# Gated cross-attention with query-axis softmax, then a top-2 expert layer

A Trainium2 kernel in Tile, and a series of changes to it. Each change is traced through the code, then its result is given.

For each of eight batches the generator `prep` normalises `x`, projects Q, K and V, splits Q and K into high and low parts through the `kst` tiles, and stores them to the DRAM tiles `qd` and `kd`. `load_heads` brings four head groups back into `kt` tiles and the four fixed buffers `qzs`. The main loop walks batch, head group and key tile: TensorE makes scores three half-items ahead, VectorE and ScalarE take the softmax over queries, and `emit_av` accumulates the weighted values two items behind. `step` interleaves `prep`, `post_hg` and `post` with this loop; they share one PSUM slot of tag `misc`, and `pe` keeps TensorE in the order in which the code emits. A second phase reads the routed slot list in blocks of 256 rows, applies each block's expert, and accumulates into `out` by indirect DMA.

## The reference

~~~python
import numpy as np
import jax
import jax.numpy as jnp
def _softmax(x, axis=-1):
    return jax.nn.softmax(x, axis=axis)
def _gelu(x):
    return jax.nn.gelu(x, approximate=True)
def _silu(x):
    return jax.nn.silu(x)
def _sigmoid(x):
    return jax.nn.sigmoid(x)
def _layernorm(x, axis=-1, eps=1e-05):
    m = jnp.mean(x, axis=axis, keepdims=True)
    v = jnp.var(x, axis=axis, keepdims=True)
    return (x - m) / jnp.sqrt(v + eps)
def _scatter_add(tgt, idx, src, axis=0):
    return tgt.at[idx].add(src)
def _segment_sum(src, seg, n):
    return jax.ops.segment_sum(src, seg, n)
kernel_name = 'mk_flamingo_gated_d1_seqx_r4_e39b7e'
def setup_inputs(seed: int=0):
    np.random.seed(seed)
    _w = jnp.asarray
    def _rec_inputs():
        import jax
        import jax.numpy as jnp
        _rk = jax.random.key(seed)
        x = -0.000929 + 1 * jax.random.normal(jax.random.fold_in(_rk, 1), (8, 512, 256), jnp.float32)
        _lenS = 512 - jax.random.randint(jax.random.fold_in(_rk, 7), (8,), 0, max(1, 512 // 4) + 1, jnp.int32)
        _lenS2 = 1601 - jax.random.randint(jax.random.fold_in(_rk, 8), (8,), 0, max(1, 1601 // 4) + 1, jnp.int32)
        _ctx_1024P = jax.random.normal(jax.random.fold_in(_rk, 11), (8, 16, 256), jnp.float32)
        _ctx_1024c = jax.random.dirichlet(jax.random.fold_in(_rk, 511), 0.3 * jnp.ones((16,), jnp.float32), (8, 1601))
        _ctx_1024t = jnp.einsum('bsk,bkd->bsd', _ctx_1024c, _ctx_1024P)
        _ctx_1024t = _ctx_1024t * jax.lax.rsqrt(jnp.mean(jnp.square(_ctx_1024t)) + 1e-12) * 0.953939
        ctx_1024 = -1.52775e-05 + 0.999936 * (_ctx_1024t + 0.3 * jax.random.normal(jax.random.fold_in(_rk, 611), (8, 1601, 256), jnp.float32))
        _g = jax.random.normal(jax.random.fold_in(_rk, 9001), (2, 1), jnp.float32)
        _g = jnp.sign(_g) * jnp.maximum(jnp.abs(_g), 1.0) + (_g == 0) * 1.0
        g_xattn = _g[0]
        g_ffn = _g[1]
        return (x, ctx_1024, g_xattn, g_ffn)
    x, ctx_1024, g_xattn, g_ffn = _rec_inputs()
    def _L0_xattn_setup():
        import jax, jax.numpy as jnp
        import numpy as np
        B, N, L, D, H = (8, 128, 1024, 256, 16)
        key = jax.random.key(seed)
        ks = jax.random.split(key, 7)
        s = 1.0 / np.sqrt(D)
        return {'q': jax.random.normal(ks[0], (B, N, D), dtype=jnp.float32), 'k': jax.random.normal(ks[1], (B, L, D), dtype=jnp.float32), 'v': jax.random.normal(ks[2], (B, L, D), dtype=jnp.float32), 'Wq': jax.random.normal(ks[3], (D, D), dtype=jnp.float32) * s, 'Wk': jax.random.normal(ks[4], (D, D), dtype=jnp.float32) * s, 'Wv': jax.random.normal(ks[5], (D, D), dtype=jnp.float32) * s, 'Wo': jax.random.normal(ks[6], (D, D), dtype=jnp.float32) * s}
    _L0_xattn_all = _L0_xattn_setup()
    _L0_xattn_in = {k: v for k, v in _L0_xattn_all.items() if k in ('Wq', 'Wk', 'Wv', 'Wo')}
    del _L0_xattn_all
    def _L0_ffn_setup():
        import jax, jax.numpy as jnp
        import numpy as np
        N_EXPERTS = 8
        TOP_K = 2
        key = jax.random.key(seed)
        k1, k2, k3, k4 = jax.random.split(key, 4)
        B, T, C, H, E = (2, 512, 256, 1024, N_EXPERTS)
        x = jax.random.normal(k1, (B, T, C), dtype=jnp.float32)
        router_w = jax.random.normal(k2, (E, C), dtype=jnp.float32) * 0.02
        w1 = jax.random.normal(k3, (E, C, H), dtype=jnp.float32) * (1.0 / np.sqrt(C))
        w2 = jax.random.normal(k4, (E, H, C), dtype=jnp.float32) * (1.0 / np.sqrt(H))
        return {'x': x, 'router_w': router_w, 'w1': w1, 'w2': w2}
    _L0_ffn_all = _L0_ffn_setup()
    _L0_ffn_in = {k: v for k, v in _L0_ffn_all.items() if k in ('router_w', 'w1', 'w2')}
    del _L0_ffn_all
    return {'x': x, 'ctx_1024': ctx_1024, 'g_xattn': g_xattn, 'g_ffn': g_ffn, 'L0_xattn_Wq': _L0_xattn_in['Wq'], 'L0_xattn_Wk': _L0_xattn_in['Wk'], 'L0_xattn_Wv': _L0_xattn_in['Wv'], 'L0_xattn_Wo': _L0_xattn_in['Wo'], 'L0_ffn_router_w': _L0_ffn_in['router_w'], 'L0_ffn_w1': _L0_ffn_in['w1'], 'L0_ffn_w2': _L0_ffn_in['w2']}
def reference(x, ctx_1024, g_xattn, g_ffn, L0_xattn_Wq, L0_xattn_Wk, L0_xattn_Wv, L0_xattn_Wo, L0_ffn_router_w, L0_ffn_w1, L0_ffn_w2):
    import jax
    import jax.numpy as jnp
    def _L0_xattn_ref(q, k, v, Wq, Wk, Wv, Wo):
        import jax, jax.numpy as jnp
        import numpy as np
        B, N, L, D, H = (8, 128, 1024, 256, 16)
        Bq, Nq, Dm = q.shape
        Lk = k.shape[1]
        Hh = H
        Dh = Dm // Hh
        scale = Dm ** (-0.5)
        qh = (q @ Wq.T).reshape(Bq, Nq, Hh, Dh).transpose(0, 2, 1, 3)
        kh = (k @ Wk.T).reshape(Bq, Lk, Hh, Dh).transpose(0, 2, 1, 3)
        vh = (v @ Wv.T).reshape(Bq, Lk, Hh, Dh).transpose(0, 2, 1, 3)
        attn = jnp.einsum('bhnc,bhlc->bhnl', qh * scale, kh)
        attn = jax.nn.softmax(attn, axis=2)
        attn = attn / jnp.sum(attn, axis=-1, keepdims=True)
        out = jnp.einsum('bhnl,bhlc->bhnc', attn, vh)
        out = out.transpose(0, 2, 1, 3).reshape(Bq, Nq, Dm)
        return out @ Wo.T
    def _L0_ffn_ref(x, router_w, w1, w2):
        import jax, jax.numpy as jnp
        import numpy as np
        N_EXPERTS = 8
        TOP_K = 2
        B, T, C = x.shape
        E = N_EXPERTS
        xf = x.reshape(-1, C)
        logits = jnp.einsum('nc,ec->ne', xf, router_w)
        probs = jax.nn.softmax(logits, axis=-1)
        top_w, top_i = jax.lax.top_k(probs, TOP_K)
        top_w = top_w / jnp.sum(top_w, axis=-1, keepdims=True)
        comb = jnp.einsum('nk,nke->ne', top_w, jax.nn.one_hot(top_i, E, dtype=xf.dtype))
        h = jax.nn.gelu(jnp.einsum('nc,ech->enh', xf, w1), approximate=False)
        y = jnp.einsum('enh,ehc->enc', h, w2)
        out = jnp.einsum('ne,enc->nc', comb, y)
        return out.reshape(B, T, C)
    x = x + jnp.tanh(g_xattn[0]) * _L0_xattn_ref(_layernorm(x, axis=-1), ctx_1024, ctx_1024, L0_xattn_Wq, L0_xattn_Wk, L0_xattn_Wv, L0_xattn_Wo)
    x = x + jnp.tanh(g_ffn[0]) * _L0_ffn_ref(_layernorm(x, axis=-1), L0_ffn_router_w, L0_ffn_w1, L0_ffn_w2)
    return x
_drawn_inputs = setup_inputs
def setup_inputs(seed=0):
    import zlib
    import numpy as np
    out = dict(_drawn_inputs(seed))
    spreads = {}
    factors = {}
    for name, (base, spread) in spreads.items():
        noise = np.random.default_rng([zlib.crc32(name.encode()), seed]).standard_normal(out[name].shape)
        drawn = base * np.exp(spread * noise) if base else spread * noise
        out[name] = jnp.asarray(drawn.astype(out[name].dtype))
    for name, factor in factors.items():
        out[name] = (out[name] * factor).astype(out[name].dtype)
    return out
~~~

## The kernel

This version passes the check below.

~~~python
from contextlib import ExitStack
import concourse.bass as bass
import concourse.tile as tile
from concourse import mybir
from concourse._compat import with_exitstack
F32 = mybir.dt.float32
F32R = mybir.dt.float32r
I32 = mybir.dt.int32
U32 = mybir.dt.uint32
AF = mybir.ActivationFunctionType
ALU = mybir.AluOpType
AX = mybir.AxisListType
PS = bass.MemoryType.PSUM
DR = bass.MemoryType.DRAM
N, D, L, H, DH = 512, 256, 1601, 16, 16
E, HID = 8, 1024
NLT = 13
CH = [(0, 384), (384, 384), (768, 384), (1152, 449)]
LAG = 2
AHEAD = 3
BLK = 256
EPS = 1e-5
@with_exitstack
def gated_xattn_moe(ctx: ExitStack, tc, x, ctxT, g1, g2, wqT, wkT, wvT, woT, rwT, w1, w2, cmat, crow, out):
    nc = tc.nc
    B = x.shape[0]
    T = B * N
    CAP = T
    NROW = E * CAP + BLK
    NBLK = (2 * T + E * (BLK - 1)) // BLK
    def pe(ins):
        tc.keep_in_program_order(ins)
    xnt = nc.dram_tensor("xn_table", (T + 128, D), F32).ap()
    lst = nc.dram_tensor("slot_list", (NROW, 2), I32).ap()
    const = ctx.enter_context(tc.tile_pool(name="const", bufs=1))
    ident = const.tile([128, 128], F32, name="ident")
    nc.sync.dma_start(out=ident, in_=cmat[0])
    upper = const.tile([128, 128], F32, name="upper")
    nc.sync.dma_start(out=upper, in_=cmat[1])
    ones = const.tile([128, 128], F32, name="ones")
    nc.gpsimd.memset(ones, 1.0)
    rows = const.tile([128, 3, 64], F32, name="rows")
    nc.sync.dma_start(out=rows, in_=crow)
    iota8 = rows[:, 0, 0:E]
    ebase = rows[:, 1, 0:E]
    iotab = rows[:, 2, 0:NBLK]
    pidf = rows[:, 0, 63:64]
    mhalf = const.tile([128, 4], F32, name="mhalf")
    nc.gpsimd.memset(mhalf, -0.5)
    tg = const.tile([128, 2], F32, name="tg")
    nc.sync.dma_start(out=tg[:, 0:1], in_=g1.rearrange("(a b) -> a b", a=1).to_broadcast([128, 1]))
    nc.sync.dma_start(out=tg[:, 1:2], in_=g2.rearrange("(a b) -> a b", a=1).to_broadcast([128, 1]))
    nc.scalar.activation(tg, tg, AF.Tanh)
    cum = const.tile([128, E], F32, name="cum")
    nc.gpsimd.memset(cum, 0.0)
    actx = ExitStack()
    w = actx.enter_context(tc.tile_pool(name="w", bufs=1))
    ws = {}
    for nm, src in (("q", wqT), ("k", wkT), ("v", wvT), ("o", woT)):
        t = w.tile([128, 2, D], F32, name="w" + nm)
        nc.sync.dma_start(out=t, in_=src.rearrange("(k p) f -> p k f", p=128))
        ws[nm] = t
    rw = w.tile([128, 2, E], F32, name="rw")
    nc.sync.dma_start(out=rw, in_=rwT.rearrange("(k p) e -> p k e", p=128))
    li = w.tile([128, NROW // 128, 2], I32, name="li")
    nc.gpsimd.memset(li.rearrange("p a c -> p (a c)"), 0)
    nc.vector.tensor_scalar(li[:, :, 0], li[:, :, 0], pidf, float(T), ALU.add, ALU.add)
    nc.sync.dma_start(out=lst.rearrange("(a p) c -> p a c", p=128), in_=li)
    z = w.tile([128, D], F32, name="z")
    nc.gpsimd.memset(z, 0.0)
    nc.sync.dma_start(out=xnt[T:T + 128, :], in_=z)
    nc.sync.dma_start(out=out[T:T + 128, :], in_=z)
    NQ = 4
    qzs = []
    for i in range(NQ):
        t = w.tile([128, 4, N], F32R, name=f"qz{i}")
        nc.vector.memset(t.rearrange("p a n -> p (a n)").bitcast(F32), 0.0)
        qzs.append(t)
    vxs = []
    for i in range(2):
        t = w.tile([128, NLT, H, DH + 1], F32, name=f"vx{i}")
        nc.gpsimd.memset(t[:, :, :, DH], 1.0)
        vxs.append(t)
    NV = LAG + 2
    vps = []
    for i in range(NV):
        t = w.tile([128, 4, 32], F32, name=f"vp{i}")
        nc.gpsimd.memset(t.rearrange("p a n -> p (a n)"), 0.0)
        vps.append(t)
    dpool = actx.enter_context(tc.tile_pool(name="dscr", bufs=2, space=DR))
    cpool = actx.enter_context(tc.tile_pool(name="ctx", bufs=3))
    kstp = actx.enter_context(tc.tile_pool(name="kst", bufs=3))
    ktp = actx.enter_context(tc.tile_pool(name="kt", bufs=4))
    xp = actx.enter_context(tc.tile_pool(name="xp", bufs=1))
    sm = actx.enter_context(tc.tile_pool(name="sm", bufs=4))
    ep = actx.enter_context(tc.tile_pool(name="ep", bufs=LAG + 1))
    sps = actx.enter_context(tc.tile_pool(name="sps", bufs=3, space=PS))
    avp = actx.enter_context(tc.tile_pool(name="avp", bufs=1, space=PS))
    mps = actx.enter_context(tc.tile_pool(name="mps", bufs=1, space=PS))
    KT, QZ, XT = {}, {}, {}
    def misc(name):
        t = mps.tile([128, 512], F32, name=name, tag="misc")
        return t
    def layernorm(src, dst, nm):
        st = sm.tile([128, 4, 6], F32, name="st" + nm, tag="st", bufs=2)
        mv = sm.tile([128, 4, 2], F32, name="mv" + nm, tag="mv", bufs=2)
        for t in range(4):
            nc.vector.bn_stats(st[:, t, :], src[:, t, :])
            nc.vector.bn_aggr(mv[:, t, :], st[:, t, :])
        rs = sm.tile([128, 4], F32, name="rs" + nm, tag="rs", bufs=2)
        nm_ = sm.tile([128, 4], F32, name="nm" + nm, tag="nmn", bufs=2)
        nc.gpsimd.tensor_scalar(rs, mv[:, :, 1], EPS, None, ALU.add)
        nc.gpsimd.tensor_tensor(rs, rs, mhalf, ALU.pow)
        nc.gpsimd.tensor_scalar(nm_, mv[:, :, 0], -1.0, None, ALU.mult)
        for t in range(4):
            nc.gpsimd.tensor_scalar(dst[:, t, :], src[:, t, :], nm_[:, t:t + 1], rs[:, t:t + 1], ALU.add, ALU.mult)
    def transposed(src, dst, k, nm):
        ps = misc(nm)
        for t in range(4):
            pe(nc.tensor.transpose(ps[:, 128 * t:128 * t + 128], src[:, t, 128 * k:128 * k + 128], ident))
        nc.vector.tensor_copy(dst[:, k, :], ps)
    def prep(b):
        xt = xp.tile([128, 4, D], F32, name=f"x{b}", tag="x", bufs=2)
        nc.sync.dma_start(out=xt, in_=x[b].rearrange("(t p) d -> p t d", p=128))
        XT[b] = xt
        cts = []
        for c, (o, n) in enumerate(CH):
            ct = cpool.tile([128, 2, 449], F32, name=f"ct{b}_{c}", tag="ct")
            nc.sync.dma_start(out=ct[:, :, 0:n], in_=ctxT[b].rearrange("(k p) l -> p k l", p=128)[:, :, o:o + n])
            cts.append(ct)
            if c == 2:
                break
        xn = xp.tile([128, 4, D], F32, name=f"xn{b}", tag="xn")
        layernorm(xt, xn, f"a{b}")
        yield
        xnT = xp.tile([128, 2, N], F32, name=f"xnT{b}", tag="xnT")
        for k in range(2):
            transposed(xn, xnT, k, f"tp{b}_{k}")
            yield
        qd = dpool.tile([2, D, N], F32, name=f"qd{b}", tag="qd")
        for m in range(2):
            ps = misc(f"qp{b}_{m}")
            for k in range(2):
                pe(nc.tensor.matmul(ps, ws["q"][:, k, 128 * m:128 * m + 128], xnT[:, k, :], start=k == 0, stop=k == 1))
            qs = kstp.tile([128, 2, N], F32R, name=f"qs{b}_{m}", tag="kst")
            nc.scalar.activation(qs[:, 0, :], ps, AF.Copy, scale=-1.0 / 16.0)
            nc.vector.scalar_tensor_tensor(qs[:, 1, :], ps, -1.0 / 16.0, qs[:, 0, :].bitcast(F32), ALU.mult, ALU.subtract)
            nc.sync.dma_start(out=qd[:, 128 * m:128 * m + 128, :].rearrange("a p n -> p a n"), in_=qs.bitcast(F32))
            yield
        kd = dpool.tile([2, D, L], F32, name=f"kd{b}", tag="kd")
        vx = vxs[b % 2]
        for c, (o, n) in enumerate(CH):
            if c == 3:
                ct = cpool.tile([128, 2, 449], F32, name=f"ct{b}_{c}", tag="ct")
                nc.sync.dma_start(out=ct[:, :, 0:n], in_=ctxT[b].rearrange("(k p) l -> p k l", p=128)[:, :, o:o + n])
                cts.append(ct)
            ct = cts[c]
            for m in range(2):
                ps = misc(f"kp{b}_{c}_{m}")
                for k in range(2):
                    pe(nc.tensor.matmul(ps[:, 0:n], ws["k"][:, k, 128 * m:128 * m + 128], ct[:, k, 0:n], start=k == 0, stop=k == 1))
                ks = kstp.tile([128, 2, N], F32R, name=f"ks{b}_{c}_{m}", tag="kst")
                nc.scalar.copy(ks[:, 0, 0:n], ps[:, 0:n])
                nc.vector.tensor_tensor(ks[:, 1, 0:n], ps[:, 0:n], ks[:, 0, 0:n].bitcast(F32), ALU.subtract)
                nc.sync.dma_start(out=kd[:, 128 * m:128 * m + 128, o:o + n].rearrange("a p l -> p a l"), in_=ks[:, :, 0:n].bitcast(F32))
                yield
            lts = list(range(o // 128, o // 128 + 3)) + ([12] if c == 3 else [])
            for g in range(0, len(lts), 2):
                sub = lts[g:g + 2]
                ps = misc(f"vq{b}_{c}_{g}")
                for i, lt in enumerate(sub):
                    r = min(128, L - 128 * lt)
                    lo = 128 * lt - o
                    for k in range(2):
                        pe(nc.tensor.matmul(ps[0:r, 256 * i:256 * i + 256], ct[:, k, lo:lo + r], ws["v"][:, k, :], start=k == 0, stop=k == 1))
                rr = [min(128, L - 128 * lt) for lt in sub]
                if len(set(rr)) == 1:
                    nc.vector.tensor_copy(vx[0:rr[0], sub[0]:sub[0] + len(sub), :, 0:DH],
                                          ps[0:rr[0], 0:256 * len(sub)].rearrange("p (s h d) -> p s h d", s=len(sub), d=DH))
                else:
                    for i, lt in enumerate(sub):
                        nc.vector.tensor_copy(vx[0:rr[i], lt, :, 0:DH], ps[0:rr[i], 256 * i:256 * i + 256].rearrange("p (h d) -> p h d", d=DH))
                yield
        SRC[b] = (kd, qd)
    SRC = {}
    loaded = set()
    s_done = set()
    def load_heads():
        for b in SRC:
            for hg in range(4):
                if (b, hg) in loaded or (b > 0 and (b - 1, hg) not in s_done):
                    continue
                loaded.add((b, hg))
                kd, qd = SRC[b]
                kt = ktp.tile([128, 2, L], F32R, name=f"kt{b}_{hg}", tag="kt")
                qz = qzs[hg]
                for par in range(2):
                    for r in range(4):
                        p0 = 64 * par + 16 * r
                        s = kd[r // 2, 64 * hg:64 * hg + 64, :].rearrange("(p a d) l -> a d p l", p=2, a=2)[par]
                        nc.sync.dma_start(out=kt[p0:p0 + 16, :, :].bitcast(F32), in_=s)
                        s = qd[r % 2, 64 * hg:64 * hg + 64, :].rearrange("(p a d) n -> a d p n", p=2, a=2)[par]
                        nc.sync.dma_start(out=qz[p0:p0 + 16].rearrange("q (p a) n -> q a p n", a=2)[:, par].bitcast(F32), in_=s)
                KT[b, hg] = kt
                QZ[b, hg] = qz
                if b > 0:
                    return
    AN = {}
    def post_hg(b, hg, avs):
        if hg == 0:
            an = xp.tile([128, 4, D], F32, name=f"an{b}", tag="an")
            AN[b] = an
        ps = misc(f"avt{b}_{hg}")
        for t in range(4):
            pe(nc.tensor.transpose(ps[:, 128 * t:128 * t + 128], avs[:, 128 * t:128 * t + 128], ident))
        v = ps.rearrange("p (t j c) -> p t j c", t=4, j=4)
        rd = sm.tile([128, 4, 4], F32, name=f"rd{b}_{hg}", tag="rd", bufs=2)
        nc.vector.reciprocal(rd, v[:, :, :, DH])
        nc.vector.tensor_tensor(AN[b][:, :, 64 * hg:64 * hg + 64].rearrange("p t (j d) -> p t j d", d=DH), v[:, :, :, 0:DH],
                                rd.unsqueeze(3).to_broadcast([128, 4, 4, DH]), ALU.mult)
        yield
        if hg == 3:
            yield from post(b)
    def post(b):
        an, xt = AN[b], XT[b]
        anT = xp.tile([128, 2, N], F32, name=f"anT{b}", tag="xnT2")
        for k in range(2):
            transposed(an, anT, k, f"at{b}_{k}")
            yield
        x1 = xp.tile([128, 4, D], F32, name=f"x1{b}", tag="x1")
        for g in range(2):
            ps = misc(f"op{b}_{g}")
            for i in range(2):
                t = 2 * g + i
                for k in range(2):
                    pe(nc.tensor.matmul(ps[:, 256 * i:256 * i + 256], anT[:, k, 128 * t:128 * t + 128], ws["o"][:, k, :], start=k == 0, stop=k == 1))
            nc.vector.scalar_tensor_tensor(x1[:, 2 * g:2 * g + 2, :].rearrange("p a d -> p (a d)"), ps, tg[:, 0:1],
                                           xt[:, 2 * g:2 * g + 2, :].rearrange("p a d -> p (a d)"), ALU.mult, ALU.add)
            yield
        nc.sync.dma_start(out=out[N * b:N * b + N, :].rearrange("(t p) d -> p t d", p=128), in_=x1)
        xn = xp.tile([128, 4, D], F32, name=f"xm{b}", tag="an")
        layernorm(x1, xn, f"f{b}")
        nc.sync.dma_start(out=xnt[N * b:N * b + N, :].rearrange("(t p) d -> p t d", p=128), in_=xn)
        yield
        xnT = xp.tile([128, 2, N], F32, name=f"xmT{b}", tag="xnT2")
        for k in range(2):
            transposed(xn, xnT, k, f"xt{b}_{k}")
            yield
        ps = misc(f"lg{b}")
        for t in range(4):
            for k in range(2):
                pe(nc.tensor.matmul(ps[:, E * t:E * t + E], xnT[:, k, 128 * t:128 * t + 128], rw[:, k, :], start=k == 0, stop=k == 1))
        lg = sm.tile([128, 4, E], F32, name=f"lgs{b}", tag="lg", bufs=2)
        nc.vector.tensor_copy(lg.rearrange("p t e -> p (t e)"), ps[:, 0:4 * E])
        yield
        mx = sm.tile([128, 4, 8], F32, name=f"mx{b}", tag="mx", bufs=2)
        ix = sm.tile([128, 4, 8], U32, name=f"ix{b}", tag="ix", bufs=2)
        for t in range(4):
            nc.vector.max(mx[:, t, :], lg[:, t, :])
            nc.vector.max_index(ix[:, t, :], mx[:, t, :], lg[:, t, :])
        ixf = sm.tile([128, 2, 4], F32, name=f"ixf{b}", tag="ixf", bufs=2)
        nc.vector.tensor_copy(ixf, ix[:, :, 0:2].rearrange("p t k -> p k t"))
        oh = sm.tile([128, 2, 4, E], F32, name=f"oh{b}", tag="oh", bufs=2)
        for k in range(2):
            nc.vector.tensor_tensor(oh[:, k], iota8.unsqueeze(1).to_broadcast([128, 4, E]),
                                    ixf[:, k, :].unsqueeze(2).to_broadcast([128, 4, E]), ALU.is_equal)
        ms = sm.tile([128, 4, E], F32, name=f"ms{b}", tag="ms", bufs=2)
        nc.gpsimd.tensor_tensor(ms, oh[:, 0], oh[:, 1], ALU.add)
        cs = sm.tile([128, 4, E], F32, name=f"cs{b}", tag="cs", bufs=2)
        for t in range(4):
            nc.gpsimd.tensor_copy(cs[:, t, :], cum)
            nc.gpsimd.tensor_tensor(cum, cum, ms[:, t, :], ALU.add)
        yield
        ps = misc(f"rk{b}")
        for t in range(4):
            pe(nc.tensor.matmul(ps[:, E * t:E * t + E], upper, ms[:, t, :], start=True, stop=False))
            pe(nc.tensor.matmul(ps[:, E * t:E * t + E], ones, cs[:, t, :], start=False, stop=True))
        rk = sm.tile([128, 4, E], F32, name=f"rks{b}", tag="rk", bufs=2)
        nc.vector.tensor_tensor(rk, ps[:, 0:4 * E].rearrange("p (t e) -> p t e", e=E), ebase.unsqueeze(1).to_broadcast([128, 4, E]), ALU.add)
        yield
        for k in range(2):
            nc.gpsimd.tensor_tensor(oh[:, k], oh[:, k], rk, ALU.mult)
        df = sm.tile([128, 2, 4], F32, name=f"df{b}", tag="df", bufs=2)
        nc.vector.tensor_reduce(df, oh, AX.X, ALU.add)
        di = sm.tile([128, 8], I32, name=f"di{b}", tag="di", bufs=2)
        nc.vector.tensor_copy(di, df.rearrange("p k t -> p (k t)"))
        ee = sm.tile([128, 4], F32, name=f"ee{b}", tag="ee", bufs=2)
        nc.gpsimd.tensor_tensor(ee, mx[:, :, 1], mx[:, :, 0], ALU.subtract)
        nc.scalar.activation(ee, ee, AF.Exp)
        wt = sm.tile([128, 2, 4], F32, name=f"wt{b}", tag="wt", bufs=2)
        nc.gpsimd.tensor_scalar(wt[:, 0, :], ee, 1.0, None, ALU.add)
        nc.vector.reciprocal(wt[:, 0, :], wt[:, 0, :])
        nc.gpsimd.tensor_tensor(wt[:, 1, :], ee, wt[:, 0, :], ALU.mult)
        en = sm.tile([128, 8, 2], I32, name=f"en{b}", tag="en", bufs=2)
        nc.gpsimd.tensor_scalar(en[:, :, 1].bitcast(F32), wt.rearrange("p k t -> p (k t)"), tg[:, 1:2], None, ALU.mult)
        for t in range(4):
            nc.gpsimd.tensor_scalar(en[:, t::4, 0], pidf.to_broadcast([128, 2]), float(N * b + 128 * t), None, ALU.add)
        for i in range(8):
            nc.gpsimd.indirect_dma_start(out=lst, out_offset=bass.IndirectOffsetOnAxis(di[:, i:i + 1], 0),
                                         in_=en[:, i, :], in_offset=None, bounds_check=NROW - 1, oob_is_err=False)
            if i % 2:
                yield
    def run_all(g):
        for _ in g:
            pass
    work = []
    def step(n=1):
        for _ in range(n):
            while work:
                try:
                    next(work[0])
                    break
                except StopIteration:
                    work.pop(0)
    run_all(prep(0))
    load_heads()
    its = [(b, hg, lt) for b in range(B) for hg in range(4) for lt in range(NLT)]
    NP = 2 * len(its)
    S, ET = {}, {}
    av = [None]
    def rows_of(lt):
        return min(128, L - 128 * lt)
    def emit_s(p):
        if p >= NP:
            return
        b, hg, lt = its[p // 2]
        pr = p % 2
        r = rows_of(lt)
        s = sps.tile([128, 2, N], F32, name=f"s{p}", tag="s")
        S[p] = s
        for h in range(2):
            pe(nc.tensor.matmul(s[0:r, h, :], KT[b, hg][:, pr, 128 * lt:128 * lt + r], QZ[b, hg][:, 2 * pr + h, :], start=True, stop=True))
        if lt == NLT - 1 and pr == 1:
            s_done.add((b, hg))
    def emit_av(it):
        if it < 0 or it >= len(its):
            return
        b, hg, lt = its[it]
        r = rows_of(lt)
        if lt == 0:
            a = avp.tile([128, N], F32, name=f"av{it}", tag="av")
            av[0] = a
        for j in range(4):
            pe(nc.tensor.matmul(av[0][32 * j:32 * j + 32, :], vps[it % NV][0:r, j, :], ET[it][0:r, j, :], start=lt == 0, stop=lt == NLT - 1))
        del ET[it]
        if lt == NLT - 1:
            avs = sm.tile([128, N], F32, name=f"avs{it}", tag="avs", bufs=2)
            nc.scalar.copy(avs, av[0])
            work.insert(0, post_hg(b, hg, avs))
    for p in range(AHEAD):
        emit_s(p)
    for p in range(NP + 2 * LAG):
        it, pr = p // 2, p % 2
        if p < NP:
            b, hg, lt = its[it]
            r = rows_of(lt)
            if hg == 0 and lt == 0 and pr == 0 and b + 1 < B:
                work.append(prep(b + 1))
            if pr == 0:
                e = ep.tile([128, 4, N], F32, name=f"e{it}", tag="e")
                ET[it] = e
                rc = sm.tile([128, 4], F32, name=f"rc{it}", tag="rc")
            s = S.pop(p)
            nm = sm.tile([128, 2], F32, name=f"nm{p}", tag="nm")
            nc.vector.tensor_reduce(nm[0:r], s[0:r], AX.X, ALU.min)
            for h in range(2):
                j = 2 * pr + h
                nc.scalar.activation(ET[it][0:r, j, :], s[0:r, h, :], AF.Exp, bias=nm[0:r, h:h + 1], scale=-1.0, accum_out=rc[0:r, j:j + 1])
            if pr == 1:
                nc.vector.reciprocal(rc[0:r], rc[0:r])
                nc.gpsimd.tensor_tensor(vps[it % NV][0:r, :, 0:DH + 1], vxs[b % 2][0:r, lt, 4 * hg:4 * hg + 4, :],
                                        rc[0:r].unsqueeze(2).to_broadcast([r, 4, DH + 1]), ALU.mult)
        emit_s(p + AHEAD)
        if pr == 0:
            emit_av(it - LAG)
        else:
            step()
            load_heads()
    while work:
        step()
    actx.close()
    fctx = ExitStack()
    fc = fctx.enter_context(tc.tile_pool(name="fc", bufs=1))
    wp = fctx.enter_context(tc.tile_pool(name="fw", bufs=2))
    fp = fctx.enter_context(tc.tile_pool(name="fp", bufs=2))
    tps = fctx.enter_context(tc.tile_pool(name="tps", bufs=2, space=PS))
    hps = fctx.enter_context(tc.tile_pool(name="hps", bufs=3, space=PS))
    yps = fctx.enter_context(tc.tile_pool(name="yps", bufs=2, space=PS))
    ps = tps.tile([128, 512], F32, name="cnt", tag="t")
    pe(nc.tensor.matmul(ps[:, 0:E], ones, cum, start=True, stop=True))
    ci = fc.tile([128, E], I32, name="ci")
    nc.vector.tensor_scalar(ci, ps[:, 0:E], float(BLK - 1), None, ALU.add)
    nc.vector.tensor_scalar(ci, ci, 8, None, ALU.arith_shift_right)
    nb = fc.tile([128, E], F32, name="nb")
    nc.vector.tensor_copy(nb, ci)
    cb = fc.tile([128, E], F32, name="cb")
    nc.vector.tensor_copy(cb[:, 0:1], nb[:, 0:1])
    for e in range(1, E):
        nc.vector.tensor_tensor(cb[:, e:e + 1], cb[:, e - 1:e], nb[:, e:e + 1], ALU.add)
    be = fc.tile([128, NBLK], F32, name="be")
    bs = fc.tile([128, NBLK], F32, name="bs")
    tmp = fc.tile([128, NBLK], F32, name="tmp")
    nc.vector.memset(be, 0.0)
    nc.vector.memset(bs, 0.0)
    for e in range(E):
        nc.vector.tensor_scalar(tmp, iotab, cb[:, e:e + 1], None, ALU.is_ge)
        nc.vector.tensor_tensor(be, be, tmp, ALU.add)
        nc.vector.scalar_tensor_tensor(bs, tmp, nb[:, e:e + 1], bs, ALU.mult, ALU.add)
    nc.vector.tensor_tensor(bs, iotab, bs, ALU.subtract)
    nc.vector.tensor_scalar(bs, bs, float(BLK), None, ALU.mult)
    nc.vector.scalar_tensor_tensor(bs, be, float(CAP), bs, ALU.mult, ALU.add)
    bi = fc.tile([128, 2, NBLK], I32, name="bi")
    nc.vector.tensor_scalar(bi[:, 0, :], bs, float(E * CAP), None, ALU.min)
    nc.vector.tensor_scalar(bi[:, 1, :], be, float(E - 1), None, ALU.min)
    st = {}
    sp_last = [None]
    def pin_sp(n0):
        for ins in list(nc.cur_bb.bb.instructions)[n0:]:
            if ins.engine == mybir.EngineType.SP:
                if sp_last[0] is not None:
                    tc.add_manual_dep(ins, sp_last[0], mybir.DependencyInfo(mybir.DependencyClass.NoSync, mybir.DependencyReason.DATA), reason="order")
                sp_last[0] = ins.name
    def load(i):
        n0 = len(nc.cur_bb.bb.instructions)
        row = nc.sync.value_load(bi[0:1, 0, i:i + 1], min_val=0, max_val=E * CAP)
        ex = nc.sync.value_load(bi[0:1, 1, i:i + 1], min_val=0, max_val=E - 1)
        ids = fp.tile([128, 2, 2], I32, name=f"ids{i}", tag="ids", bufs=4)
        nc.sync.dma_start(out=ids, in_=lst[bass.DynSlice(row, BLK), :].rearrange("(s p) c -> p s c", p=128))
        wa = wp.tile([128, 2, HID], F32, name=f"wa{i}", tag="wa")
        nc.sync.dma_start(out=wa, in_=w1[bass.DynSlice(ex, 1), :, :].rearrange("o (k p) h -> p (o k) h", p=128))
        wb = wp.tile([128, 8, D], F32, name=f"wb{i}", tag="wb")
        nc.sync.dma_start(out=wb, in_=w2[bass.DynSlice(ex, 1), :, :].rearrange("o (k p) h -> p (o k) h", p=128))
        pin_sp(n0)
        xr = fp.tile([128, 2, D], F32, name=f"xr{i}", tag="xr")
        for s in range(2):
            nc.gpsimd.indirect_dma_start(out=xr[:, s, :], out_offset=None, in_=xnt, in_offset=bass.IndirectOffsetOnAxis(ids[:, s, 0:1], 0),
                                         bounds_check=T + 127, oob_is_err=False)
        was = wp.tile([128, 2, 2, HID], F32R, name=f"was{i}", tag="was")
        wbs = wp.tile([128, 2, 8, D], F32R, name=f"wbs{i}", tag="wbs")
        for src, dst in ((wa.rearrange("p k h -> p (k h)"), was.rearrange("p a k h -> p a (k h)")),
                         (wb.rearrange("p k h -> p (k h)"), wbs.rearrange("p a k h -> p a (k h)"))):
            nc.scalar.copy(dst[:, 0, :], src)
            nc.gpsimd.tensor_tensor(dst[:, 1, :], src, dst[:, 0, :].bitcast(F32), ALU.subtract)
        st[i] = (ids, xr, was, wbs)
    def xpose(i):
        ids, xr, was, wbs = st[i]
        ps = tps.tile([128, 512], F32, name=f"xps{i}", tag="t")
        for k in range(2):
            for s in range(2):
                pe(nc.tensor.transpose(ps[:, 256 * k + 128 * s:256 * k + 128 * s + 128], xr[:, s, 128 * k:128 * k + 128], ident))
        xs = fp.tile([128, 2, 2, BLK], F32R, name=f"xs{i}", tag="xs")
        nc.vector.tensor_copy(xs[:, 0].rearrange("p k n -> p (k n)"), ps)
        nc.vector.tensor_tensor(xs[:, 1].rearrange("p k n -> p (k n)"), ps, xs[:, 0].rearrange("p k n -> p (k n)").bitcast(F32), ALU.subtract)
        st[i] = (ids, xs, was, wbs)
    def gemm1(i):
        ids, xs, was, wbs = st[i]
        hs = fp.tile([128, 2, 8, BLK], F32R, name=f"hs{i}", tag="hs")
        for g in range(4):
            ps = hps.tile([128, 2, BLK], F32, name=f"hp{i}_{g}", tag="h")
            for u in range(2):
                m = 2 * g + u
                n = 0
                for k in range(2):
                    for a, c in ((0, 0), (0, 1), (1, 0)):
                        pe(nc.tensor.matmul(ps[:, u, :], was[:, a, k, 128 * m:128 * m + 128], xs[:, c, k, :], start=n == 0, stop=n == 5))
                        n += 1
            gl = fp.tile([128, 2, BLK], F32, name=f"gl{i}_{g}", tag="gl", bufs=3)
            nc.scalar.activation(gl, ps, AF.Gelu)
            nc.vector.tensor_copy(hs[:, 0, 2 * g:2 * g + 2, :], gl)
            nc.vector.tensor_tensor(hs[:, 1, 2 * g:2 * g + 2, :], gl, hs[:, 0, 2 * g:2 * g + 2, :].bitcast(F32), ALU.subtract)
        st[i] = (ids, hs, wbs)
    def gemm2(i):
        ids, hs, wbs = st.pop(i)
        ps = yps.tile([128, 2, D], F32, name=f"yp{i}", tag="y")
        ys = fp.tile([128, 2, D], F32, name=f"ys{i}", tag="ys")
        for s in range(2):
            n = 0
            for k in range(8):
                for a, c in ((0, 0), (0, 1), (1, 0)):
                    pe(nc.tensor.matmul(ps[:, s, :], hs[:, a, k, 128 * s:128 * s + 128], wbs[:, c, k, :], start=n == 0, stop=n == 23))
                    n += 1
            nc.vector.tensor_scalar(ys[:, s, :], ps[:, s, :], ids[:, s, 1:2].bitcast(F32), None, ALU.mult)
            nc.gpsimd.indirect_dma_start(out=out, out_offset=bass.IndirectOffsetOnAxis(ids[:, s, 0:1], 0), in_=ys[:, s, :], in_offset=None,
                                         bounds_check=T + 127, oob_is_err=True, compute_op=ALU.add)
    load(0)
    xpose(0)
    load(1)
    gemm1(0)
    for i in range(NBLK):
        if i + 1 < NBLK:
            xpose(i + 1)
            gemm1(i + 1)
        gemm2(i)
        if i + 2 < NBLK:
            load(i + 2)
    fctx.close()
_INS = ["x", "ctx_1024", "g_xattn", "g_ffn", "L0_xattn_Wq", "L0_xattn_Wk", "L0_xattn_Wv", "L0_xattn_Wo", "L0_ffn_router_w", "L0_ffn_w1", "L0_ffn_w2"]
def _layout(inputs):
    import numpy as np
    c = np.ascontiguousarray
    B = inputs["x"].shape[0]
    a = {
        "x": c(inputs["x"]),
        "ctxT": c(np.transpose(inputs["ctx_1024"], (0, 2, 1))),
        "g1": c(inputs["g_xattn"]),
        "g2": c(inputs["g_ffn"]),
        "wqT": c(np.transpose(inputs["L0_xattn_Wq"])),
        "wkT": c(np.transpose(inputs["L0_xattn_Wk"])),
        "wvT": c(np.transpose(inputs["L0_xattn_Wv"])),
        "woT": c(np.transpose(inputs["L0_xattn_Wo"])),
        "rwT": c(np.transpose(inputs["L0_ffn_router_w"])),
        "w1": c(inputs["L0_ffn_w1"]),
        "w2": c(inputs["L0_ffn_w2"]),
    }
    cm = np.zeros((2, 128, 128), np.float32)
    cm[0] = np.eye(128)
    cm[1] = np.triu(np.ones((128, 128)), 1)
    cr = np.zeros((128, 3, 64), np.float32)
    cr[:, 0, 0:E] = np.arange(E)
    cr[:, 0, 63] = np.arange(128)
    cr[:, 1, 0:E] = np.arange(E) * (B * N)
    cr[:, 2, :] = np.arange(64)
    a["cmat"], a["crow"] = cm, cr
    return a
def kernel(**inputs):
    import numpy as np
    import concourse.bacc as bacc
    from concourse.bass_utils import run_bass_kernel_spmd
    arrays = _layout({k: np.asarray(inputs[k]) for k in _INS})
    B = arrays["x"].shape[0]
    nc = bacc.Bacc("TRN2", target_bir_lowering=False, num_devices=1)
    args = [nc.dram_tensor(k, a.shape, mybir.dt.from_np(a.dtype), kind="ExternalInput").ap() for k, a in arrays.items()]
    o = nc.dram_tensor("out", (B * N + 128, D), F32, kind="ExternalOutput").ap()
    with tile.TileContext(nc) as tc:
        gated_xattn_moe(tc, *args, o)
    r = run_bass_kernel_spmd(nc, [arrays], core_ids=[0])
    return r.results[0]["out"][:B * N].reshape(B, N, D)
~~~

## The check

Each version is built for the chip and then run in the instruction-level simulator with its race detector on. The run must end, and the outputs must be finite and agree with the reference within bounds. A version can fail by a data race (a PSUM bank conflict among them), a semaphore race, a deadlock, NaN or inf, wrong values, a read of memory that it has not written, or a refusal by the build. The simulator fills memory that was never written with NaN and refuses most reads of bytes that still belong to an earlier tile. Tile gives a tile its slot at its first write; tiles of one tag take their slots in the order in which the code first writes them, while other ready work may be reordered; a deadlock over slots is found when the kernel is built.

## Change 1, to the kernel above

This one passes the check and is taken as given; some later changes start from it.

~~~diff
--- before.py
+++ after.py
@@ -180,7 +180,7 @@
                 else:
                     for i, lt in enumerate(sub):
                         nc.vector.tensor_copy(vx[0:rr[i], lt, :, 0:DH], ps[0:rr[i], 256 * i:256 * i + 256].rearrange("p (h d) -> p h d", d=DH))
-                yield
+                yield 0.9
         SRC[b] = (kd, qd)
     SRC = {}
     loaded = set()
~~~

## Change 2, to the kernel above

~~~diff
--- before.py
+++ after.py
@@ -89,7 +89,7 @@
         vps.append(t)
     dpool = actx.enter_context(tc.tile_pool(name="dscr", bufs=2, space=DR))
     cpool = actx.enter_context(tc.tile_pool(name="ctx", bufs=3))
-    kstp = actx.enter_context(tc.tile_pool(name="kst", bufs=3))
+    kstp = actx.enter_context(tc.tile_pool(name="kst", bufs=2))
     ktp = actx.enter_context(tc.tile_pool(name="kt", bufs=4))
     xp = actx.enter_context(tc.tile_pool(name="xp", bufs=1))
     sm = actx.enter_context(tc.tile_pool(name="sm", bufs=4))
~~~

The change cuts the `kst` pool, which stages the split Q and K projections, from three buffers to two. Two things are to be checked: whether each `qs` or `ks` slot is released by its store to `qd` or `kd` without waiting on a later tile of the tag, and whether no stretch of `prep` needs more than two `kst` tiles live at once.

`qs` and `ks` are the only tiles of tag `kst`. Each is written by one ScalarE and one VectorE instruction that read `ps`, then read by one `nc.sync.dma_start` into `qd` or `kd`; no later line touches it. The third tile therefore waits for the first tile's store, and that store waits only for instructions emitted before it, so no wait points forward.

A `prep` makes 2 `qs` and 4 × 2 `ks` tiles. For each of the ten, both writes and the store stand between the same two yields, and `post_hg` and `post` take no `kst` tile. Two slots hold the current tile and one still being stored. The stores read only written columns, all 512 of `qs` and `0:n` of `ks`. The pool shrinks by 4096 bytes per partition, so every other pool keeps its room.

Verdict: it passes the check.

Result: the version passed the check.

## Change 3, on top of change 1

~~~diff
--- before.py
+++ after.py
@@ -119,6 +119,9 @@
         for t in range(4):
             pe(nc.tensor.transpose(ps[:, 128 * t:128 * t + 128], src[:, t, 128 * k:128 * k + 128], ident))
         nc.vector.tensor_copy(dst[:, k, :], ps)
+    def split(src, dst, n):
+        nc.gpsimd.tensor_scalar(dst[:, 0, 0:n], src[:, 0:n], 1.0, 0.0, ALU.mult, ALU.add)
+        nc.gpsimd.tensor_tensor(dst[:, 1, 0:n], src[:, 0:n], dst[:, 0, 0:n].bitcast(F32), ALU.subtract)
     def prep(b):
         xt = xp.tile([128, 4, D], F32, name=f"x{b}", tag="x", bufs=2)
         nc.sync.dma_start(out=xt, in_=x[b].rearrange("(t p) d -> p t d", p=128))
@@ -142,11 +145,14 @@
             ps = misc(f"qp{b}_{m}")
             for k in range(2):
                 pe(nc.tensor.matmul(ps, ws["q"][:, k, 128 * m:128 * m + 128], xnT[:, k, :], start=k == 0, stop=k == 1))
+                if k == 0:
+                    yield -0.9
+            qr = kstp.tile([128, N], F32, name=f"qr{b}_{m}", tag="kraw", bufs=2)
+            nc.scalar.activation(qr, ps, AF.Copy, scale=-1.0 / 16.0)
             qs = kstp.tile([128, 2, N], F32R, name=f"qs{b}_{m}", tag="kst")
-            nc.scalar.activation(qs[:, 0, :], ps, AF.Copy, scale=-1.0 / 16.0)
-            nc.vector.scalar_tensor_tensor(qs[:, 1, :], ps, -1.0 / 16.0, qs[:, 0, :].bitcast(F32), ALU.mult, ALU.subtract)
+            split(qr, qs, N)
             nc.sync.dma_start(out=qd[:, 128 * m:128 * m + 128, :].rearrange("a p n -> p a n"), in_=qs.bitcast(F32))
-            yield
+            yield 0.9
         kd = dpool.tile([2, D, L], F32, name=f"kd{b}", tag="kd")
         vx = vxs[b % 2]
         for c, (o, n) in enumerate(CH):
@@ -159,11 +165,14 @@
                 ps = misc(f"kp{b}_{c}_{m}")
                 for k in range(2):
                     pe(nc.tensor.matmul(ps[:, 0:n], ws["k"][:, k, 128 * m:128 * m + 128], ct[:, k, 0:n], start=k == 0, stop=k == 1))
+                    if k == 0:
+                        yield -0.7
+                kr = kstp.tile([128, N], F32, name=f"kr{b}_{c}_{m}", tag="kraw", bufs=2)
+                nc.scalar.copy(kr[:, 0:n], ps[:, 0:n])
                 ks = kstp.tile([128, 2, N], F32R, name=f"ks{b}_{c}_{m}", tag="kst")
-                nc.scalar.copy(ks[:, 0, 0:n], ps[:, 0:n])
-                nc.vector.tensor_tensor(ks[:, 1, 0:n], ps[:, 0:n], ks[:, 0, 0:n].bitcast(F32), ALU.subtract)
+                split(kr, ks, n)
                 nc.sync.dma_start(out=kd[:, 128 * m:128 * m + 128, o:o + n].rearrange("a p l -> p a l"), in_=ks[:, :, 0:n].bitcast(F32))
-                yield
+                yield 0.7
             lts = list(range(o // 128, o // 128 + 3)) + ([12] if c == 3 else [])
             for g in range(0, len(lts), 2):
                 sub = lts[g:g + 2]
~~~

The change evacuates the Q and K projections into a `kraw` tile that `split` divides on GpSimd, and adds yields between the two matmuls of each Q and K accumulation. Two things are to be checked: whether the single `misc` slot is never needed by `post_hg` or `post` while `prep` is suspended mid-accumulation, and whether `prep(b + 1)` with its added yields finishes before `emit_s` reads `KT`.

`step` takes one yield per call and drops its value. Items 0 to 13 take fourteen from `prep(1)`; the fourteenth is `yield -0.7` in chunk 1, `m` = 0, with `kp1_1_0` half accumulated in the one `misc` slot. At item 14 `post_hg` goes to the front of `work`, and its transposes need that slot ahead of the second matmul in the order `pe` keeps. That is a circle, and a fault.

`prep(b + 1)` now has 31 yields and a closing resume. `post_hg` and `post` take 15 + 3 in the same batch. Fifty steps precede the first `emit_s` of batch `b + 1`, and 18 + 31 + 1 = 50, so `KT` is filled in time.

`kraw` adds 2 × 2 KiB. The Trainium skill's SBUF page gives about 208 KiB usable per partition. `const` and `w` take 75 KiB, `ctx` 10.6, `kst` 12 + 4, `kt` 50.1, `xp` 28 and `sm` 7.2, about 187. `ep` needs 24 and about 21 remain. Pool space is reserved while the body is traced, before slots are scheduled, so this fault comes first.

Verdict: the build refuses it.

Result: the version was refused by the build.

~~~text
ValueError: Not enough space for pool "ep" with 24 kb per partition, max_allocated=0 in MemoryType.SB. There was 20.875 kb per partition left
  Pool allocated at kernel.py:96
  line 544, in kernel: gated_xattn_moe(tc, *args, o)
~~~

## Change 4, on top of change 1

This one passes the check and is taken as given; a later change starts from it.

~~~diff
--- before.py
+++ after.py
@@ -89,7 +89,7 @@
         vps.append(t)
     dpool = actx.enter_context(tc.tile_pool(name="dscr", bufs=2, space=DR))
     cpool = actx.enter_context(tc.tile_pool(name="ctx", bufs=3))
-    kstp = actx.enter_context(tc.tile_pool(name="kst", bufs=3))
+    kstp = actx.enter_context(tc.tile_pool(name="kst", bufs=2))
     ktp = actx.enter_context(tc.tile_pool(name="kt", bufs=4))
     xp = actx.enter_context(tc.tile_pool(name="xp", bufs=1))
     sm = actx.enter_context(tc.tile_pool(name="sm", bufs=4))
@@ -119,6 +119,9 @@
         for t in range(4):
             pe(nc.tensor.transpose(ps[:, 128 * t:128 * t + 128], src[:, t, 128 * k:128 * k + 128], ident))
         nc.vector.tensor_copy(dst[:, k, :], ps)
+    def split(src, dst, n):
+        nc.gpsimd.tensor_scalar(dst[:, 0, 0:n], src[:, 0:n], 1.0, 0.0, ALU.mult, ALU.add)
+        nc.gpsimd.tensor_tensor(dst[:, 1, 0:n], src[:, 0:n], dst[:, 0, 0:n].bitcast(F32), ALU.subtract)
     def prep(b):
         xt = xp.tile([128, 4, D], F32, name=f"x{b}", tag="x", bufs=2)
         nc.sync.dma_start(out=xt, in_=x[b].rearrange("(t p) d -> p t d", p=128))
~~~

## Change 5, to the kernel above

~~~diff
--- before.py
+++ after.py
@@ -181,30 +181,19 @@
                     for i, lt in enumerate(sub):
                         nc.vector.tensor_copy(vx[0:rr[i], lt, :, 0:DH], ps[0:rr[i], 256 * i:256 * i + 256].rearrange("p (h d) -> p h d", d=DH))
                 yield
-        SRC[b] = (kd, qd)
-    SRC = {}
-    loaded = set()
-    s_done = set()
-    def load_heads():
-        for b in SRC:
-            for hg in range(4):
-                if (b, hg) in loaded or (b > 0 and (b - 1, hg) not in s_done):
-                    continue
-                loaded.add((b, hg))
-                kd, qd = SRC[b]
-                kt = ktp.tile([128, 2, L], F32R, name=f"kt{b}_{hg}", tag="kt")
-                qz = qzs[hg]
-                for par in range(2):
-                    for r in range(4):
-                        p0 = 64 * par + 16 * r
-                        s = kd[r // 2, 64 * hg:64 * hg + 64, :].rearrange("(p a d) l -> a d p l", p=2, a=2)[par]
-                        nc.sync.dma_start(out=kt[p0:p0 + 16, :, :].bitcast(F32), in_=s)
-                        s = qd[r % 2, 64 * hg:64 * hg + 64, :].rearrange("(p a d) n -> a d p n", p=2, a=2)[par]
-                        nc.sync.dma_start(out=qz[p0:p0 + 16].rearrange("q (p a) n -> q a p n", a=2)[:, par].bitcast(F32), in_=s)
-                KT[b, hg] = kt
-                QZ[b, hg] = qz
-                if b > 0:
-                    return
+        for hg in range(4):
+            kt = ktp.tile([128, 2, L], F32R, name=f"kt{b}_{hg}", tag="kt")
+            qz = qzs[(4 * b + hg) % NQ]
+            for par in range(2):
+                for r in range(4):
+                    p0 = 64 * par + 16 * r
+                    s = kd[r // 2, 64 * hg:64 * hg + 64, :].rearrange("(p a d) l -> a d p l", p=2, a=2)[par]
+                    nc.sync.dma_start(out=kt[p0:p0 + 16, :, :].bitcast(F32), in_=s)
+                    s = qd[r % 2, 64 * hg:64 * hg + 64, :].rearrange("(p a d) n -> a d p n", p=2, a=2)[par]
+                    nc.sync.dma_start(out=qz[p0:p0 + 16].rearrange("q (p a) n -> q a p n", a=2)[:, par].bitcast(F32), in_=s)
+            KT[b, hg] = kt
+            QZ[b, hg] = qz
+        yield
     AN = {}
     def post_hg(b, hg, avs):
         if hg == 0:
@@ -313,7 +302,6 @@
                 except StopIteration:
                     work.pop(0)
     run_all(prep(0))
-    load_heads()
     its = [(b, hg, lt) for b in range(B) for hg in range(4) for lt in range(NLT)]
     NP = 2 * len(its)
     S, ET = {}, {}
@@ -330,8 +318,6 @@
         S[p] = s
         for h in range(2):
             pe(nc.tensor.matmul(s[0:r, h, :], KT[b, hg][:, pr, 128 * lt:128 * lt + r], QZ[b, hg][:, 2 * pr + h, :], start=True, stop=True))
-        if lt == NLT - 1 and pr == 1:
-            s_done.add((b, hg))
     def emit_av(it):
         if it < 0 or it >= len(its):
             return
@@ -375,7 +361,6 @@
             emit_av(it - LAG)
         else:
             step()
-            load_heads()
     while work:
         step()
     actx.close()
~~~

The change removes `load_heads` and its `s_done` gate, and issues all four head loads of a batch at the end of `prep`. Two things are to be checked: whether every score matmul of batch `b` on `qzs[hg]` is emitted before `prep(b + 1)` writes that buffer, and whether each new `kt` tile's slot is released by matmuls that do not depend on the loads queued behind it.

With `NQ` = 4, `qzs[(4 * b + hg) % NQ]` is `qzs[hg]` in every batch. `prep(1)` joins `work` at item 0 and issues its head loads on its 22nd resume. One step goes to `post_hg(0, 0)` at item 14, so those loads are emitted at item 22. By then `emit_s` has reached `p` = 48, which is `hg` 1, `lt` 11, `pr` 0. The remaining score matmuls of `hg` 1 and all of `hg` 2 and 3 of batch 0 are emitted after `qzs[1]`, `qzs[2]` and `qzs[3]` are overwritten from batch 1's `qd`. Dependencies follow emission order: these matmuls wait for the loads and then pair `KT[0, hg]` with batch 1's queries. Nothing races. In batches 1 to 6 the post work moves the loads to item 38, which still spoils `hg` 3 from `lt` 1, `pr` 1 on.

The `kt` slots do come free. The matmuls releasing `kt0_1` wait for the `qzs[1]` loads, but those loads need no pool slot and may be scheduled past a waiting `kt` load. The kernel runs to its end with scores of the wrong batch.

Verdict: it gives wrong values.

Result: the version gave wrong values.

~~~text
output 0 (8, 512, 256): relative error 5.520e-02 (under 2e-2 is asked for); farthest at (4, 267, 130): -0.03898429870605469 for 1.6307926177978516
~~~

## Change 6, on top of change 4

~~~diff
--- before.py
+++ after.py
@@ -176,6 +176,8 @@
                     lo = 128 * lt - o
                     for k in range(2):
                         pe(nc.tensor.matmul(ps[0:r, 256 * i:256 * i + 256], ct[:, k, lo:lo + r], ws["v"][:, k, :], start=k == 0, stop=k == 1))
+                    if i == 0 and len(sub) > 1:
+                        yield 0.9
                 rr = [min(128, L - 128 * lt) for lt in sub]
                 if len(set(rr)) == 1:
                     nc.vector.tensor_copy(vx[0:rr[0], sub[0]:sub[0] + len(sub), :, 0:DH],
@@ -183,7 +185,7 @@
                 else:
                     for i, lt in enumerate(sub):
                         nc.vector.tensor_copy(vx[0:rr[i], lt, :, 0:DH], ps[0:rr[i], 256 * i:256 * i + 256].rearrange("p (h d) -> p h d", d=DH))
-                yield 0.9
+                yield
         SRC[b] = (kd, qd)
     SRC = {}
     loaded = set()
@@ -209,6 +211,7 @@
                 if b > 0:
                     return
     AN = {}
+    scattered = [False]
     def post_hg(b, hg, avs):
         if hg == 0:
             an = xp.tile([128, 4, D], F32, name=f"an{b}", tag="an")
@@ -299,22 +302,26 @@
         for t in range(4):
             nc.gpsimd.tensor_scalar(en[:, t::4, 0], pidf.to_broadcast([128, 2]), float(N * b + 128 * t), None, ALU.add)
         for i in range(8):
-            nc.gpsimd.indirect_dma_start(out=lst, out_offset=bass.IndirectOffsetOnAxis(di[:, i:i + 1], 0),
-                                         in_=en[:, i, :], in_offset=None, bounds_check=NROW - 1, oob_is_err=False)
-            if i % 2:
-                yield
+            sc = nc.gpsimd.indirect_dma_start(out=lst, out_offset=bass.IndirectOffsetOnAxis(di[:, i:i + 1], 0),
+                                              in_=en[:, i, :], in_offset=None, bounds_check=NROW - 1, oob_is_err=False)
+            if scattered[0]:
+                tc.declare_no_dep(sc.ins, group="slots", reason="every row of the list is written by one scatter")
+            tc.add_to_no_dep_group("slots", sc.ins)
+            scattered[0] = True
+            yield 0.3
     def run_all(g):
         for _ in g:
             pass
     work = []
-    def step(n=1):
-        for _ in range(n):
-            while work:
-                try:
-                    next(work[0])
-                    break
-                except StopIteration:
-                    work.pop(0)
+    credit = [0.0]
+    def step():
+        credit[0] = min(credit[0] + 0.85, 1.5)
+        while work and credit[0] > 0:
+            try:
+                c = next(work[0])
+                credit[0] -= 0.45 if c is None else c
+            except StopIteration:
+                work.pop(0)
     run_all(prep(0))
     load_heads()
     its = [(b, hg, lt) for b in range(B) for hg in range(4) for lt in range(NLT)]
~~~

The change paces `step` by a credit, adds a yield inside the paired V projections, and puts the `lst` scatters in a no-dependency group. Two things are to be checked: whether no other generator writes a `misc` tile while `prep` is suspended between a pair's matmuls, and whether every scatter stays ordered after the initial fill of `lst` and before the `ids` loads.

The fourteen steps of items 0 to 13 grant 14 × 0.85 = 11.9 of credit, and each ends at or below zero, so the cap of 1.5 never binds. `prep(1)` spends 5 × 0.45, then 2.7 in each of chunks 0 to 2, then 2 × 0.45, which is 11.25. The fourteenth step goes on and stops at `yield 0.9`, with only the first half of `vq1_3_0` written in the one `misc` slot. At item 14 `emit_av(12)` inserts `post_hg(0, 0)` at the front of `work`, and the next step, with 0.6 of credit, emits its transposes into `avt0_0`.

Group "slots" receives only `sc.ins`, so every scatter stays ordered after the fill of `lst`, and the `ids` loads after every scatter.

The circle is at `misc`. `avt0_0` needs the slot of `vq1_3_0`. That slot is released after the `tensor_copy` into `vx`, which needs the matmuls of `i` = 1. Those are emitted after the transposes, and `pe` keeps TensorE in that order. One slot, two tiles, and each waits for the other.

Verdict: it deadlocks.

Result: the version deadlocked.

~~~text
DeadlockException: Deadlock detected!
Tile x2_1798 (needed by I-1799, InstDMACopy from kernel.py::127) is waiting for a slot of tag 'x' of pool 'xp' (bufs=2); all of that tag's slots are held by x0_144, x1_397.
Tile avt0_0_853 (needed by I-854, InstMatmult from kernel.py::221) is waiting for a slot of tag 'misc' of pool 'mps' (bufs=1); all of that tag's slots are held by vq1_3_0_825.
Tile e16_890 (needed by I-894, InstActivation from kernel.py::378) is waiting for a slot of tag 'e' of pool 'ep' (bufs=3); all of that tag's slots are held by e13_803, e14_828, e15_864.
Tile kt1_1_1109 (needed by I-1110, InstDMACopy from kernel.py::206) is waiting for a slot of tag 'kt' of pool 'kt' (bufs=4); all of that tag's slots are held by kt0_1_319, kt0_2_336, kt0_3_353, kt1_0_916.
[cut]
~~~
